# A change to a kernel

A Trainium2 kernel in raw Bass. Each change is traced through the code before it is run; then its result is given, and at the end why.

## The inputs

The reference program's inputs, by name, type and shape:

~~~text
x: float32 [4, 512, 512]
ctx_1024: float32 [4, 512, 256]
L0_xattn_in_proj_w: float32 [512, 256]
L0_xattn_conv_w: float32 [512, 4]
L0_xattn_conv_b: float32 [512]
L0_xattn_x_proj_w: float32 [48, 512]
L0_xattn_dt_proj_w: float32 [512, 16]
L0_xattn_dt_proj_b: float32 [512]
L0_xattn_A_log: float32 [512, 16]
L0_xattn_D: float32 [512]
L0_ffn_wa: float32 [512, 16]
L0_ffn_rg: float32 [16, 512, 256]
L0_ffn_rgb: float32 [16, 256]
L0_ffn_rw1: float32 [16, 512, 256]
L0_ffn_rb1: float32 [16, 256]
L0_ffn_rw2: float32 [16, 256, 512]
L0_ffn_rb2: float32 [16, 512]
L0_ffn_sg: float32 [2, 512, 256]
L0_ffn_sgb: float32 [2, 256]
L0_ffn_sw1: float32 [2, 512, 256]
L0_ffn_sb1: float32 [2, 256]
L0_ffn_sw2: float32 [2, 256, 512]
L0_ffn_sb2: float32 [2, 512]
~~~

## The kernel

This version passes the check below. Parts that the changes do not touch are left out, as marked.

~~~python
from contextlib import ExitStack
import concourse.bass as bass
from concourse import mybir
F32 = mybir.dt.float32
F32R = mybir.dt.float32r
I32 = mybir.dt.int32
U32 = mybir.dt.uint32
ALU = mybir.AluOpType
ACT = mybir.ActivationFunctionType
AX_X = mybir.AxisListType.X
P = 128
BANK = 512
B, L, D = 4, 512, 512
DM, DI, DS, DR, DC = 256, 512, 16, 16, 4
E, SH, F, TOPK = 16, 2, 256, 2
T = B * L
NT = T // P
LT = L // P
EC = DI // P
KC = D // P
MC = DM // P
FC = F // P
STEPS = B * DS
NBLK = (T * TOPK + E * (P - 1)) // P
SLOTS = 3
RING = 4
XD = DR + 2 * DS
EPS = 1e-5
def kernel_body(nc, x, ctx_t, in_proj_t, conv_w, conv_b, x_proj_t, dt_proj_t, dt_b,
                               a_log, d_skip, wa, r_up, r_b1, r_down, r_b2, s_up, s_bg, s_b1,
                               s_down, s_b2, out):
    xn_dram = nc.dram_tensor("xn_scratch", [T + P, D], F32, kind="Internal").ap()
    pair_dram = nc.dram_tensor("pair_of_slot", [NBLK * P, 2], F32, kind="Internal").ap()
    with ExitStack() as ctx:
        def sb(name, shape, dt=F32):
            return ctx.enter_context(nc.sbuf_tensor(name, shape, dt))
        def sem(name):
            return ctx.enter_context(nc.semaphore(name))
        ps = ctx.enter_context(nc.psum_tensor("ps", [P, 8, BANK], F32))
        r0 = sb("r0", [P, 10240])
        with ExitStack() as first:
            mem = first.enter_context(nc.sbuf_tensor("mem", [P, 3 * EC * T], F32))
            acc = first.enter_context(nc.sbuf_tensor("acc", [P, NT, DI], F32))
        split = sb("split", [P, 3 * EC * T])
        split_acc = sb("split_acc", [P, NT * DI])
        ru, rd, rt = (mem[:, i * EC * T:(i + 1) * EC * T] for i in range(3))
        split_u, split_d, split_t = (split[:, i * EC * T:(i + 1) * EC * T] for i in range(3))
        def view(region, start, *shape):
            n = 1
            for s in shape:
                n *= s
            v = region[:, start:start + n]
            if len(shape) == 2:
                v = v.rearrange("p (a b) -> p a b", b=shape[1])
            if len(shape) == 3:
                v = v.rearrange("p (a b c) -> p a b c", b=shape[1], c=shape[2])
            return v
        ctx_sb = view(rt, 0, MC, T)
        inp_sb = view(rt, MC * T, MC, DI)
# ... lines 60 to 68 left out
        PROJ_BANK = DT_BANK = (0, 1, 4, 5)
        TURN_BANK = (6, 7, 2, 3)
# ... lines 71 to 73 left out
        SIDE, LAST = LT - 2, LT - 1
        SUMS = (LT - 1) + (LT - 2)
        PRODS = 1 + 2
        PAIRS = STEPS // 2
        BPAIRS = DS // 2
# ... lines 79 to 81 left out
        SIDE_BANK = (4, 5, 6, 7)
        x_head, x_rest = (tuple(view(split_d, (2 * i + part) * KC * L, KC, L) for i in range(2)) for part in range(2))
        sup_raw = view(ru, SH * KC * 2 * F, SH, KC * 2 * F).rearrange("p s (k f) -> p s k f", k=KC)
        sup_head, sup_rest = (view(split_u, part * SH * KC * 2 * F, SH, KC * 2 * F).rearrange("p s (k f) -> p s k f", k=KC)
                              for part in range(2))
        sdown_raw = view(rt, SH * FC * D, SH, FC * D).rearrange("p s (c d) -> p s c d", c=FC)
        sdown_head, sdown_rest = (view(split_t, part * SH * FC * D, SH, FC * D).rearrange("p s (c d) -> p s c d", c=FC)
                                  for part in range(2))
        sy_raw = view(rt, 2 * SH * FC * D + SH * FC * L, SH * FC, L)
        sy_head, sy_rest = (view(split_t, 2 * SH * FC * D + part * SH * FC * L, SH * FC, L) for part in range(2))
        def one_pass(ap):
            return ap.bitcast(F32R)
        UP = KC * 2 * F
        up_w = view(r0, 0, SLOTS, UP)
        b1_w = view(r0, SLOTS * UP, SLOTS, 2 * F)
        xg = view(r0, 10240 - RING * D, RING, D)
        B2_AT = EC * T - E // 2 * D
        UPS_AT = B2_AT + E * D
        LATE_AT = UPS_AT + 2 * 2 * UP
        down_w = view(mem, 0, SLOTS, FC * D).rearrange("p s (c d) -> p s c d", c=FC)
        hb = view(mem, SLOTS * FC * D, 2, 2 * F)
        b2_all = view(mem, B2_AT, E, D)
        up_head, up_rest = (tuple(view(split, UPS_AT + (2 * half + part) * UP, KC, 2 * F) for half in range(2)) for part in range(2))
        xg_head, xg_rest = (view(split, LATE_AT + part * 2 * D, 2, D) for part in range(2))
        hy_head, hy_rest = (view(split, LATE_AT + 4 * D + part * 2 * F, 2, F) for part in range(2))
        hg = view(mem, LATE_AT + 4 * D + 4 * F, 2, F)
        hy = view(mem, LATE_AT + 4 * D + 6 * F, 2, F)
        dw_head, dw_rest = (view(split_acc, part * RING * FC * D, RING, FC * D) for part in range(2))
        ident = sb("ident", [P, P])
        before = sb("before", [P, P])
        ones = sb("ones", [P, P])
        xproj_sb = sb("xproj_sb", [P, EC, XD])
        dtproj_sb = sb("dtproj_sb", [DR, DI])
        convw_sb = sb("convw_sb", [P, EC, DC])
        convb_sb = sb("convb_sb", [P, EC])
        dtb_sb = sb("dtb_sb", [P, EC])
        dskip_sb = sb("dskip_sb", [P, EC])
        nega = sb("nega", [P, EC, DS])
        bc = sb("bc", [P, NT, XD])
        bcol = sb("bcol", [P, LT - 1, 2])
        wa_raw = sb("wa_raw", [P, KC, E])
        wa_rest = sb("wa_rest", [P, KC, E])
        wa_head = sb("wa_head", [P, KC, E])
        sbg_sb = sb("sbg_sb", [P, SH, FC])
        sb1_sb = sb("sb1_sb", [P, SH, FC])
# ... lines 127 to 170 left out
        blk_load = sb("blk_load", [P, NBLK], I32)
        blk_slot = sb("blk_slot", [P, NBLK], I32)
        pair_r = sb("pair_r", [NBLK, P, 2])
        ids = sb("ids", [P, NBLK], U32)
# ... lines 175 to 189 left out
        blkc_made blkm_made new_made run_made blocks_ready pair_made ids_stored ids_loaded idst_ready ids_ready
        base_stored pad_stored
        sh_ready sg_ready sy_ready syh_made syr_made suph_made supr_made sdh_made sdr_made wah_made war_made xr_made scores_ready scores_copied logits_copied so_ready so_added
        up_0 up_1 up_2 up_3 down_0 down_1 down_2 down_3 xg_0 xg_1 xg_2 xg_3 xgt_ready xgt_copied h_ready
        hb_ready hg_ready hy_ready hyt_ready hyt_copied hyr_made xgr_made uph_made upr_made_v upr_made_p dwh_made dwr_made o_ready yb_ready y_ready y_even y_odd
        """.split()
        S = {n: sem(n) for n in names}
        def tile(tensor, t):
            return tensor[:, bass.ds(t, 1)].rearrange("p o n -> p (o n)")
        def since(eng, semaphore, count):
            if not (isinstance(count, int) and count <= 0):
                eng.wait_ge(semaphore, count)
        def wait_apart(eng, semaphore, count):
            eng.wait_ge(semaphore, count)
            eng.sem_inc(S["waits_passed"], 1)
        def up_half(slot_j, which):
            return up_w[:, bass.ds(slot_j, 1), which * (UP // 2):(which + 1) * (UP // 2)].rearrange("p o (k f) -> p (o k) f", f=2 * F)
        block = ctx.enter_context(nc.Block())
        ds = bass.ds
        @block.sync
        def _(sp):
            s = S
            sp.dma_start(inp_sb, in_proj_t).then_inc(s["loaded_first"], 16)
            sp.dma_start(convw_sb[:], conv_w).then_inc(s["loaded_first"], 16)
            sp.dma_start(convb_sb[:], conv_b).then_inc(s["loaded_first"], 16)
            for b in range(B):
                sp.dma_start(ctx_sb[:, :, b * L:(b + 1) * L], ctx_t[:, :, b * L:(b + 1) * L]).then_inc(s[f"ctx_{b}"], 16)
            sp.dma_start(xproj_sb[:], x_proj_t).then_inc(s["loaded_scan"], 16)
            sp.dma_start(dtproj_sb[:], dt_proj_t).then_inc(s["loaded_scan"], 16)
            sp.dma_start(dtb_sb[:], dt_b).then_inc(s["loaded_scan"], 16)
            sp.dma_start(dskip_sb[:], d_skip).then_inc(s["loaded_scan"], 16)
            sp.dma_start(nega[:], a_log).then_inc(s["loaded_scan"], 16)
# ... lines 222 to 246 left out
            def load(weights, r_weights, loaded, j, r):
                e = sp.value_load(blk_e[0:1, ds(j, 1)], min_val=0, max_val=E - 1)
                new = sp.value_load(blk_load[0:1, ds(j, 1)], min_val=0, max_val=1)
                slot_j = sp.value_load(blk_slot[0:1, ds(j, 1)], min_val=0, max_val=SLOTS - 1)
                sp.dma_start(weights[:, ds(slot_j, 1)], r_weights[ds(e, 1)].rearrange("e p n -> p e n"), cond=new).then_inc(s[f"{loaded}_{r}"], 16)
                if loaded == "down":
                    sp.dma_start(b1_w[:, ds(slot_j, 1)], r_b1[ds(e, 1)].unsqueeze(0).to_broadcast([P, 1, 2 * F]),
                                 cond=new).then_inc(s[f"down_{r}"], 16)
            def load_up(j, r):
                if not isinstance(j, int) or j >= SLOTS:
                    wait_apart(sp, s["upr_made_v"], j - SLOTS + 1)
                    wait_apart(sp, s["upr_made_p"], j - SLOTS + 1)
                load(up_w, r_up, "up", j, r)
            def load_down(j, r):
                if not isinstance(j, int) or j >= SLOTS:
                    wait_apart(sp, s["dwr_made"], j - SLOTS + 1)
                    wait_apart(sp, s["hb_ready"], j - SLOTS + 1)
                load(down_w, r_down, "down", j, r)
            for j in range(SLOTS):
                load_up(j, j)
            sp.wait_ge(s["sh_ready"], SH * FC * (B - 1))
# ... lines 268 to 289 left out
        def _(pool):
# ... lines 291 to 319 left out
            def less_lost(b):
                pool.wait_ge(s["lost_made"], b + 1)
                pool.wait_ge(s["relu_made"], EC * (b + 1))
                d = delta[:, :, b * L:(b + 1) * L]
                pool.tensor_tensor(d, d, e_abs[:, b % 2], ALU.subtract).then_inc(s["relu_less"], 1)
            def delta_u(b):
                pool.wait_ge(s["delta_ready"], b + 1)
                pool.wait_ge(s["xd_ready"], b + 1)
                pool.wait_ge(s["dskip_made"], EC * (b + 1))
                pool.tensor_tensor(u[:, b], delta[:, :, b * L:(b + 1) * L], u[:, b], ALU.mult).then_inc(s["du_made"], 1)
            def rstd_first(b):
                pool.wait_ge(s["ln1_var"], b + 1)
                since(pool, s["gate_ready"], EC * b)
                pool.tensor_tensor(rstd[:], var_eps[:], minus_half[:], ALU.pow).then_inc(s["ln1_rstd"], 1)
# ... lines 334 to 343 left out
            def columns(b, step_pair):
                q = b * BPAIRS + step_pair
                since(pool, s["dbut_ready"], LAST * 2 * q)
                pool.tensor_copy(bcol[:], bc[:, b * LT:b * LT + LAST, ds(2 * step_pair + DR, 2)]).then_inc(s["bcol_ready"], 1)
            def turned_products(b, n, half, step_pair):
                k = b * DS + n
                if half == 0:
                    wait_apart(pool, s["bcol_ready"], b * BPAIRS + step_pair + 1)
                if not (isinstance(k, int) and k < 2):
                    wait_apart(pool, s["dbu_ready"], EC * (k - 1))
                for lt in range(LAST):
                    pool.tensor_scalar(dbu_t[:, half, lt], du_t[:, b * LT + lt], bcol[:, lt, half:half + 1],
                                       1.0, ALU.mult, ALU.mult).then_inc(s["dbut_ready"], 1)
            def add_even(b, step_pair):
                q = b * BPAIRS + step_pair
                wait_apart(pool, s["prod_made"], PRODS * q + 1)
                since(pool, s["prod_added"], PRODS * q)
                pool.tensor_tensor(acc[:, b * LT + LAST], acc[:, b * LT + LAST], prod[0], ALU.add).then_inc(s["prod_added"], 1)
            def add_odd(b, step_pair):
                q = b * BPAIRS + step_pair
                wait_apart(pool, s["prod_made"], PRODS * q + 2)
                if isinstance(step_pair, int) and step_pair == 0:
                    since(pool, s["side_added"], b)
                    pool.tensor_copy(side, prod[1]).then_inc(s["prod_added"], 1)
                else:
                    since(pool, s["prod_added"], PRODS * (q - 1) + 2)
                    pool.tensor_tensor(side, side, prod[1], ALU.add).then_inc(s["prod_added"], 1)
                wait_apart(pool, s["prod_made"], PRODS * q + 3)
                since(pool, s["prod_added"], PRODS * q + 1)
                pool.tensor_tensor(acc[:, b * LT + LAST], acc[:, b * LT + LAST], prod[2], ALU.add).then_inc(s["prod_added"], 1)
            def add_side(b):
                pool.wait_ge(s["mac_done"], SUMS * (b + 1) * BPAIRS)
                pool.wait_ge(s["prod_added"], PRODS * (b + 1) * BPAIRS)
                pool.tensor_tensor(acc[:, b * LT + SIDE], acc[:, b * LT + SIDE], side, ALU.add).then_inc(s["side_added"], 1)
# ... lines 378 to 415 left out
            def rstd_second(b):
                pool.wait_ge(s["ln2_var"], b + 1)
                pool.tensor_tensor(rstd2[:], var_eps2[:], minus_half[:], ALU.pow).then_inc(s["ln2_rstd"], 1)
            def base(b):
                for lt in range(LT):
                    t = b * LT + lt
                    pool.wait_ge(s["xn_ready"], t + 1)
                    pool.tensor_tensor(acc[:, t], acc[:, t], xn[b % 2][:, lt], ALU.add).then_inc(s["base_xn"], 1)
                    pool.wait_ge(s["base_xn"], t + 1)
                    pool.tensor_tensor(acc[:, t], acc[:, t], sb2_sb[:, 0], ALU.add).then_inc(s["base_ready"], 1)
            def rest(to, value, head, made):
                pool.tensor_tensor(one_pass(to), value, head, ALU.subtract).then_inc(s[made], 1)
            pool.wait_ge(s["wah_made"], 1)
            rest(wa_rest[:], wa_raw[:], wa_head[:], "war_made")
# ... lines 430 to 450 left out
            for k in range(TOPK):
                for t in range(NT):
                    pool.indirect_dma_start(out=pair_dram, out_offset=bass.IndirectOffsetOnAxis(slot[:, k, t:t + 1], 0),
                                            in_=pair[:, k, t, :], in_offset=None).then_inc(s["ids_stored"], 16)
            def store_base(t):
                pool.wait_ge(s["so_added"], t + 1)
                pool.dma_start(out[t * P:(t + 1) * P, :], acc[:, t]).then_inc(s["base_stored"], 16)
            for t in range(NT - LT):
                store_base(t)
            pool.wait_ge(s["ids_ready"], 1)
            pool.wait_ge(s["xn_even_stored"], 16 * NT // 2)
            pool.wait_ge(s["xn_odd_stored"], 16 * NT // 2)
            pool.wait_ge(s["pad_stored"], 16 * 2)
            def fetch(j):
                pool.indirect_dma_start(out=xg[:, j % RING], out_offset=None, in_=xn_dram,
                                        in_offset=bass.IndirectOffsetOnAxis(ids[:, j:j + 1], 0)).then_inc(
                                            s[f"xg_{j % RING}"], 16)
            def rest_of_up(j):
                slot_j = pool.value_load(blk_slot[0:1, j:j + 1], min_val=0, max_val=SLOTS - 1)
                pool.wait_ge(s["uph_made"], 2 * j + 2)
                pool.tensor_tensor(one_pass(up_rest[j % 2][:, KC // 2:KC]), up_half(slot_j, 1), up_head[j % 2][:, KC // 2:KC],
                                   ALU.subtract).then_inc(s["upr_made_p"], 1)
            for j in range(RING):
                fetch(j)
            rest_of_up(0)
            for t in range(NT - LT, NT):
                store_base(t)
            pool.wait_ge(s["ids_ready"], 2)
            pool.wait_ge(s["base_stored"], 16 * NT)
            BEHIND = 4
            for i in range(NBLK + BEHIND):
                if 0 < i < NBLK:
                    rest_of_up(i)
                if i + RING < NBLK:
                    pool.wait_ge(s["xgt_ready"], i + 1)
                    fetch(i + RING)
# ... lines 487 to 490 left out
                if j > 0:
                    pool.wait_ge(s["y_even" if j % 2 else "y_odd"], 16 * ((j + 1) // 2))
                pool.indirect_dma_start(out=out, out_offset=bass.IndirectOffsetOnAxis(ids[:, j:j + 1], 0),
                                        in_=y_sb[:, j % 2], in_offset=None, compute_op=ALU.add).then_inc(
                                            s["y_odd" if j % 2 else "y_even"], 16)
# ... lines 496 to 498 left out
        def _(act):
# ... lines 500 to 506 left out
            def last_tap(i):
                act.wait_ge(s["proj_ready"], i + 1)
                since(act, s["u_ready"], i - 3)
                act.activation(conv[:, i % 4], ps[:, PROJ_BANK[i % 4]], ACT.Identity, bias=convb_sb[:, i % EC:i % EC + 1],
                               scale=convw_sb[:, i % EC, DC - 1:DC]).then_inc(s["conv_first"], 1)
            def silu(i):
                b, ec = i // EC, i % EC
                act.wait_ge(s["conv_done"], i + 1)
                act.activation(u[:, b, ec], conv[:, i % 4], ACT.Silu).then_inc(s["u_ready"], 1)
            def copy_x_dbl(b):
                act.wait_ge(s["xd_ready"], b + 1)
                act.copy(x_dbl[0:XD, b], ps[0:XD, 2]).then_inc(s["xd_copied"], 1)
            def copy_bc(b):
                act.wait_ge(s["bc_ready"], b + 1)
                act.copy(bc[:, b * LT:(b + 1) * LT].rearrange("p t c -> p (t c)"),
                         ps[:, 3, 0:LT * XD]).then_inc(s["bc_copied"], 1)
            def copy_d_u(t):
                act.wait_ge(s["dsk_ready"], t + 1)
                act.copy(acc[:, t], ps[:, 6 + t % 2]).then_inc(s["dsk_copied"], 1)
            def copies(b, part):
                if part == 1:
                    copy_x_dbl(b)
                    copy_d_u(LT * b)
                if part == 2:
                    copy_d_u(LT * b + 1)
                    copy_bc(b)
                if part == 3:
                    copy_d_u(LT * b + 2)
                    copy_d_u(LT * b + 3)
# ... lines 536 to 543 left out
            def exponential(b):
                since(act, s["relu_less"], b - 1)
                for ec in range(EC):
                    act.wait_ge(s["dt_ready"], b * EC + ec + 1)
                    act.activation(e_abs[:, b % 2, ec], ps[:, DT_BANK[ec]], ACT.Abs,
                                   bias=dtb_sb[:, ec:ec + 1]).then_inc(s["abs_made"], 1)
                act.wait_ge(s["abs_made"], EC * (b + 1))
                act.activation(e_abs[:, b % 2], e_abs[:, b % 2], ACT.Exp, scale=-1.0).then_inc(s["exp_made"], 1)
            def logarithm(b):
                act.wait_ge(s["lost_made"], b + 1)
                act.activation(one_e[:, b % 2], one_e[:, b % 2], ACT.Ln).then_inc(s["ln_made"], 1)
            def copy_du(b):
                for lt in range(0, LT, 2):
                    t = b * LT + lt
                    act.wait_ge(s["dut_ready"], t + 1)
                    act.copy(du_t[:, t], ps[:, TURN_BANK[lt]]).then_inc(s["dut_copied_a"], 1)
            exponential(0)
            exponential(1)
# ... lines 562 to 575 left out
            def decays(k, half):
                for ec in range(EC):
                    since(act, s["state_ready"], EC * (k - 2) + ec + 1)
                    act.activation(decay[:, half, ec, 1:L], delta[:, ec, ds((k // DS) * L + 1, L - 1)], ACT.Exp,
                                   scale=nega[:, ec, ds(k % DS, 1)]).then_inc(s["decay_ready"], 1)
            def turned_product(k, half):
                t = (k // DS) * LT + LAST
                since(act, s["dbu_ready"], EC * (k - 1))
                act.activation(dbu_t[:, half, LAST], tile(du_t, t), ACT.Copy,
                               scale=tile(bc, t)[:, ds(k % DS + DR, 1)]).then_inc(s["dbut_made_a"], 1)
            def product(q, which):
                odd, lt = ((0, LAST), (1, SIDE), (1, LAST))[which]
                k = 2 * q + odd
                t = (k // DS) * LT + lt
                since(act, s["prod_added"], PRODS * (q - 1) + which + 1)
                act.wait_ge(s["st_ready"], LT * k + lt + 1)
                act.activation(prod[which], ps[:, 4 + lt], ACT.Copy,
                               scale=tile(bc, t)[:, ds(k % DS + DR + DS, 1)]).then_inc(s["prod_made"], 1)
            turned_product(0, 0)
            decays(0, 0)
# ... lines 596 to 619 left out
            def gates(b):
                act.wait_ge(s["ln1_ready"], b + 1)
                since(act, s["gt_ready"], LT * b)
                for ec in range(EC):
                    act.activation(gate[:, ec], xb[b % 2][:, ec], ACT.Silu, bias=shift[:, ec:ec + 1],
                                   scale=rstd[:, ec:ec + 1]).then_inc(s["gate_ready"], 1)
            def turn_normed(b):
                for lt in range(LT):
                    t = b * LT + lt
                    act.wait_ge(s["xnt_ready"], t + 1)
                    if b >= 2:
                        act.wait_ge(s["sh_ready"], SH * FC * (b - 1))
                        act.wait_ge(s["scores_ready"], b - 1)
                    act.copy(one_pass(x_head[b % 2][:, :, lt * P:(lt + 1) * P]), ps[:, SIDE_BANK[lt]].rearrange(
                        "p (k n) -> p k n", n=P)).then_inc(s["xnt_copied"], 1)
            def gelu(i):
                q = i % (SH * FC)
                act.wait_ge(s["sh_ready"], i + 1)
                since(act, s["sy_ready"], i - 1)
                act.activation(sg[:, i % 2], ps[:, 2 * (i % 2)], ACT.Gelu,
                               bias=sbg_sb[:, q // FC, q % FC:q % FC + 1]).then_inc(s["sg_ready"], 1)
            def hidden_heads(i):
                q = i % (SH * FC)
                act.wait_ge(s["sy_ready"], i + 1)
                act.copy(one_pass(sy_head[:, q]), sy_raw[:, q]).then_inc(s["syh_made"], 1)
            def copy_scores(b):
                act.wait_ge(s["scores_ready"], b + 1)
                if b == 1:
                    act.wait_ge(s["side_added"], B)
                since(act, s["logits_ready"], LT * (b - 1))
                act.copy(scores[b % 2], ps[0:E, SIDE_BANK[1]]).then_inc(s["scores_copied"], 1)
            def copy_logits(first, last):
                act.wait_ge(s["logits_ready"], LT * (last + 1))
                act.copy(aff[:, first * LT:(last + 1) * LT].rearrange("p t e -> p (t e)"),
                         ps[:, SIDE_BANK[0], first * LT * E:(last + 1) * LT * E]).then_inc(s["logits_copied"], 1)
            act.preload_act_table(ACT.Silu)
            act.wait_ge(s["loaded_shared"], 16 * 5)
            act.copy(one_pass(wa_head[:]), wa_raw[:]).then_inc(s["wah_made"], 1)
            product(PAIRS - 1, 0)
            act.wait_ge(s["st_ready"], LT * (STEPS - 1))
# ... lines 660 to 662 left out
            act.wait_ge(s["dbu_ready"], EC * STEPS)
            act.copy(one_pass(sup_head[:, 0]), sup_raw[:, 0]).then_inc(s["suph_made"], 1)
            act.copy(one_pass(sup_head[:, 1]), sup_raw[:, 1]).then_inc(s["suph_made"], 1)
            turn_normed(0)
            gates(1)
            act.wait_ge(s["loaded_sdown"], 16)
            act.copy(one_pass(sdown_head), sdown_raw).then_inc(s["sdh_made"], 1)
            act.wait_ge(s["prod_added"], PRODS * PAIRS)
            gelu(0)
# ... lines 672 to 709 left out
            def turn_tokens(j, half):
                act.wait_ge(s["xgt_ready"], j + 1)
                since(act, s["h_ready"], j - 1)
                act.copy(one_pass(xg_head[:, half]), ps[:, 4 + half]).then_inc(s["xgt_copied"], 1)
            def hidden_gate(j, half):
                act.wait_ge(s["hb_ready"], j + 1)
                act.activation(hg[:, half], hb[:, half, 0:F], ACT.Gelu).then_inc(s["hg_ready"], 1)
            def turn_hidden(j, half):
                act.wait_ge(s["hyt_ready"], j + 1)
                act.copy(one_pass(hy_head[:, half]), ps[:, 2 + half, 0:F]).then_inc(s["hyt_copied"], 1)
            def up_heads(j, r, round_):
                slot_j = act.value_load(blk_slot[0:1, ds(j, 1)], min_val=0, max_val=SLOTS - 1)
                if not isinstance(j, int) or j >= 2:
                    wait_apart(act, s["h_ready"], j - 1)
                wait_apart(act, s[f"up_{r}"], 16 * (round_ + 1))
                for which in range(2):
                    act.copy(one_pass(up_head[r % 2][:, which * (KC // 2):(which + 1) * (KC // 2)]), up_half(slot_j, which)).then_inc(s["uph_made"], 1)
            def down_heads(j, r, round_):
                slot_j = act.value_load(blk_slot[0:1, ds(j, 1)], min_val=0, max_val=SLOTS - 1)
                if not isinstance(j, int) or j >= RING:
                    wait_apart(act, s["o_ready"], j - RING + 1)
                wait_apart(act, s[f"down_{r}"], 2 * 16 * (round_ + 1))
                act.copy(one_pass(dw_head[:, r]), down_w[:, ds(slot_j, 1)].rearrange("p o c d -> p (o c d)")).then_inc(s["dwh_made"], 1)
            def block_result(j, half, pair):
                act.wait_ge(s["yb_ready"], j + 1)
                if not (isinstance(pair, int) and pair <= 0):
                    wait_apart(act, s["y_odd" if half else "y_even"], 16 * pair)
                act.activation(y_sb[:, half], yb[:, half], ACT.Copy, scale=row_w[:, ds(j, 1)]).then_inc(s["y_ready"], 1)
            def step(j, round_, r):
                hidden_gate(j, r % 2)
                if not isinstance(j, int) or j + 2 < NBLK:
                    up_heads(j + 2, (r + 2) % RING, round_ + (r + 2) // RING)
                if not isinstance(j, int) or j + 1 < NBLK:
                    down_heads(j + 1, (r + 1) % RING, round_ + (r + 1) // RING)
                if not isinstance(j, int) or j >= 2:
                    block_result(j - 2, r % 2, (RING // 2) * round_ + (r - 2) // 2)
                turn_hidden(j, r % 2)
                if not isinstance(j, int) or j + 3 < NBLK:
                    turn_tokens(j + 3, (r + 1) % 2)
            up_heads(0, 0, 0)
# ... lines 750 to 766 left out
        def _(dve):
# ... lines 768 to 778 left out
            def one_and_lost(b):
                e_b, one_b = e_abs[:, b % 2], one_e[:, b % 2]
                dve.wait_ge(s["exp_made"], b + 1)
                if b < 2:
                    dve.wait_ge(s["dsk_ready"], LT * (B - 2 + b + 1))
                else:
                    dve.wait_ge(s["delta_ready"], b - 1)
                dve.tensor_scalar(one_b, e_b, 1.0, None, ALU.add).then_inc(s["onep_made"], 1)
                dve.wait_ge(s["onep_made"], b + 1)
                dve.scalar_tensor_tensor(out=e_b, in0=one_b, scalar=-1.0, in1=e_b, op0=ALU.add,
                                         op1=ALU.subtract).then_inc(s["lost_made"], 1)
            def relu(b):
                for ec in range(EC):
                    dve.wait_ge(s["abs_made"], b * EC + ec + 1)
                    dve.tensor_scalar(delta[:, ec, b * L:(b + 1) * L], ps[:, DT_BANK[ec]], dtb_sb[:, ec:ec + 1], 0.0,
                                      ALU.add, ALU.max).then_inc(s["relu_made"], 1)
            def add_logarithm(b):
                d = delta[:, :, b * L:(b + 1) * L]
                dve.wait_ge(s["ln_made"], b + 1)
                dve.wait_ge(s["relu_less"], b + 1)
                dve.tensor_tensor(d, one_e[:, b % 2], d, ALU.add).then_inc(s["delta_ready"], 1)
            def delta_u(b):
                dve.wait_ge(s["delta_ready"], b + 1)
                dve.wait_ge(s["xd_ready"], b + 1)
                dve.wait_ge(s["dskip_made"], EC * (b + 1))
                dve.tensor_tensor(u[:, b], delta[:, :, b * L:(b + 1) * L], u[:, b], ALU.mult).then_inc(s["du_last"], 1)
# ... lines 805 to 817 left out
            def copy_du(b):
                for lt in range(1, LT, 2):
                    t = b * LT + lt
                    dve.wait_ge(s["dut_ready"], t + 1)
                    dve.tensor_copy(du_t[:, t], ps[:, TURN_BANK[lt]]).then_inc(s["dut_copied_v"], 1)
# ... lines 823 to 845 left out
            def scans(k, half):
                since(dve, s["st_ready"], LT * (k - 1))
                for ec in range(0, EC, 2):
                    dve.wait_ge(s["decay_ready"], EC * k + ec + 2)
                    dve.wait_ge(s["dbu_ready"], EC * k + ec + 2)
                    dve.tensor_tensor_scan(state[:, half, ec:ec + 2].rearrange("p e l -> p (e l)"),
                                           decay[:, half, ec:ec + 2].rearrange("p e l -> p (e l)"),
                                           ps[:, ec:ec + 2].rearrange("p e l -> p (e l)"), 0.0, ALU.mult,
                                           ALU.add).then_inc(s["state_ready"], 2)
            def sums(q, odd):
                k = 2 * q + odd
                first = SUMS * q + (LAST if odd else 0)
                since(dve, s["mac_done"], first)
                for lt in range(SIDE if odd else LAST):
                    t = (k // DS) * LT + lt
                    dve.wait_ge(s["st_ready"], LT * k + lt + 1)
                    dve.scalar_tensor_tensor(
                        out=tile(acc, t), in0=ps[:, 4 + lt], scalar=tile(bc, t)[:, ds(k % DS + DR + DS, 1)],
                        in1=tile(acc, t), op0=ALU.mult, op1=ALU.add).then_inc(s["mac_done"], 1)
# ... lines 865 to 891 left out
            def normed(b):
                dve.wait_ge(s["ln2_aggr"], LT * (b + 1))
                dve.tensor_scalar(var_eps2[:], meanvar2[:, :, 1], EPS, None, ALU.add).then_inc(s["ln2_var"], 1)
                dve.wait_ge(s["ln2_rstd"], b + 1)
                if b >= 2:
                    dve.wait_ge(s["xn_odd_stored" if b % 2 else "xn_even_stored"], 16 * LT * (b // 2))
                    dve.wait_ge(s["xnt_ready"], LT * (b - 1))
                    dve.wait_ge(s["base_xn"], LT * (b - 1))
                for lt in range(LT):
                    dve.tensor_scalar(xn[b % 2][:, lt], acc[:, b * LT + lt], meanvar2[:, lt, 0:1], rstd2[:, lt:lt + 1],
                                      ALU.subtract, ALU.mult).then_inc(s["xn_ready"], 1)
            def token_rests(b):
                for lt in range(LT):
                    t = b * LT + lt
                    dve.wait_ge(s["xnt_copied"], t + 1)
                    cols = slice(lt * P, (lt + 1) * P)
                    dve.tensor_tensor(one_pass(x_rest[b % 2][:, :, cols]), ps[:, SIDE_BANK[lt]].rearrange("p (k n) -> p k n", n=P),
                                      x_head[b % 2][:, :, cols], ALU.subtract).then_inc(s["xr_made"], 1)
            def hidden_rests(i):
                q = i % (SH * FC)
                dve.wait_ge(s["syh_made"], i + 1)
                dve.tensor_tensor(one_pass(sy_rest[:, q]), sy_raw[:, q], sy_head[:, q], ALU.subtract).then_inc(s["syr_made"], 1)
            def hidden_shared(i):
                q = i % (SH * FC)
                dve.wait_ge(s["sg_ready"], i + 1)
                since(dve, s["so_ready"], LT * (i // (SH * FC)))
                dve.scalar_tensor_tensor(out=sy_raw[:, q], in0=ps[:, 2 * (i % 2) + 1],
                                         scalar=sb1_sb[:, q // FC, q % FC:q % FC + 1], in1=sg[:, i % 2],
                                         op0=ALU.add, op1=ALU.mult).then_inc(s["sy_ready"], 1)
            def add_shared(b, tiles):
                for lt in tiles:
                    t = b * LT + lt
                    dve.wait_ge(s["so_ready"], t + 1)
                    dve.wait_ge(s["base_ready"], t + 1)
                    dve.tensor_tensor(acc[:, t], ps[:, 6 + lt % 2], acc[:, t], ALU.add).then_inc(s["so_added"], 1)
            def pick_experts():
# ... lines 928 to 941 left out
                dve.wait_ge(s["hot_made"], TOPK)
                dve.tensor_tensor(one_pass(member[:]), hot[:, 0], hot[:, 1], ALU.add).then_inc(s["member_made"], 1)
            def weigh_pairs():
                dve.tensor_tensor(wsum[:], top[:, :, 0], top[:, :, 1], ALU.add).then_inc(s["wsum_made"], 1)
                dve.wait_ge(s["wsum_made"], 1)
                dve.reciprocal(wsum[:], wsum[:]).then_inc(s["wsum_made"], 1)
                dve.wait_ge(s["wsum_made"], 2)
                dve.tensor_copy(pair[:, :, :, 0], tok_f[:].unsqueeze(1).to_broadcast([P, TOPK, NT])).then_inc(s["pair_made"], 1)
                for k in range(TOPK):
                    dve.tensor_tensor(pair[:, k, :, 1], top[:, :, k], wsum[:], ALU.mult).then_inc(s["weights_ready"], 1)
# ... lines 952 to 1041 left out
            list_blocks()
            hidden_rests(8)
            hidden_rests(9)
            hidden_shared(10)
            hidden_rests(10)
            hidden_shared(11)
            hidden_rests(11)
            add_shared(2, every)
            for i in range(12, 16):
                hidden_shared(i)
                hidden_rests(i)
            dve.wait_ge(s["idst_ready"], 1)
            dve.tensor_copy(ids[:], ps[:, SIDE_BANK[0], 0:NBLK]).then_inc(s["ids_ready"], 1)
            dve.tensor_copy(row_w[:], ps[:, SIDE_BANK[0], NBLK:2 * NBLK]).then_inc(s["ids_ready"], 1)
            dve.wait_ge(s["blocks_ready"], 2)
            def rest_of_up(j, half):
                slot_j = dve.value_load(blk_slot[0:1, ds(j, 1)], min_val=0, max_val=SLOTS - 1)
                dve.wait_ge(s["uph_made"], 2 * j + 1)
                dve.tensor_tensor(one_pass(up_rest[half][:, 0:KC // 2]), up_half(slot_j, 0), up_head[half][:, 0:KC // 2],
                                  ALU.subtract).then_inc(s["upr_made_v"], 1)
            rest_of_up(0, 0)
            add_shared(3, every)
            def rest_of_tokens(j, half):
                dve.wait_ge(s["xgt_copied"], j + 1)
                dve.tensor_tensor(one_pass(xg_rest[:, half]), ps[:, 4 + half], xg_head[:, half], ALU.subtract).then_inc(s["xgr_made"], 1)
            def hidden_bias(j, half):
                slot_j = dve.value_load(blk_slot[0:1, ds(j, 1)], min_val=0, max_val=SLOTS - 1)
                dve.wait_ge(s["dwh_made"], j + 1)
                dve.wait_ge(s["h_ready"], j + 1)
                dve.tensor_tensor(hb[:, half], ps[:, half], tile(b1_w, slot_j), ALU.add).then_inc(s["hb_ready"], 1)
            def hidden(j, half):
                since(dve, s["hyt_ready"], j - 1)
                dve.wait_ge(s["hg_ready"], j + 1)
                dve.wait_ge(s["hb_ready"], j + 1)
                dve.tensor_tensor(hy[:, half], hg[:, half], hb[:, half, F:2 * F], ALU.mult).then_inc(s["hy_ready"], 1)
            def add_bias(j, half):
                e = dve.value_load(blk_e[0:1, ds(j, 1)], min_val=0, max_val=E - 1)
                since(dve, s["y_ready"], j - 1)
                dve.wait_ge(s["o_ready"], j + 1)
                dve.tensor_tensor(yb[:, half], ps[:, 6 + half], tile(b2_all, e), ALU.add).then_inc(s["yb_ready"], 1)
            def rest_of_hidden(j, half):
                dve.wait_ge(s["hyt_copied"], j + 1)
                dve.tensor_tensor(one_pass(hy_rest[:, half]), ps[:, 2 + half, 0:F], hy_head[:, half], ALU.subtract).then_inc(s["hyr_made"], 1)
            def rest_of_down(j, r):
                slot_j = dve.value_load(blk_slot[0:1, ds(j, 1)], min_val=0, max_val=SLOTS - 1)
                dve.wait_ge(s["dwh_made"], j + 1)
                dve.tensor_tensor(one_pass(dw_rest[:, r]), down_w[:, ds(slot_j, 1)].rearrange("p o c d -> p (o c d)"),
                                  dw_head[:, r], ALU.subtract).then_inc(s["dwr_made"], 1)
            def step(j, r):
                hidden_bias(j, r % 2)
                if not isinstance(j, int) or j >= 1:
                    rest_of_hidden(j - 1, (r - 1) % 2)
                if not isinstance(j, int) or j + 2 < NBLK:
                    rest_of_tokens(j + 2, r % 2)
                hidden(j, r % 2)
                if not isinstance(j, int) or j >= 2:
                    add_bias(j - 2, r % 2)
                if not isinstance(j, int) or j + 2 < NBLK:
                    rest_of_up(j + 2, r % 2)
                rest_of_down(j, r)
            rest_of_tokens(0, 0)
            rest_of_tokens(1, 1)
            rest_of_up(1, 1)
            for j in range(RING):
                if j == 2:
                    dve.wait_ge(s["loaded_b2"], 16 * 2)
                step(j, j)
            with dve.Fori(1, (NBLK - 2) // RING) as jj:
                for r in range(RING):
                    step(RING * jj + r, r)
            for j in range((NBLK - 2) // RING * RING, NBLK):
                step(j, j % RING)
            rest_of_hidden(NBLK - 1, (NBLK - 1) % 2)
            for j in range(NBLK - 2, NBLK):
                add_bias(j, j % 2)
        @block.tensor
        def _(pe):
            s = S
            def project_in(b):
                pe.wait_ge(s[f"ctx_{b}"], 16)
                for ec in range(EC):
                    i = b * EC + ec
                    since(pe, s["conv_done"], i - 3)
                    for mc in range(MC):
                        mm = pe.matmul(ps[:, PROJ_BANK[i % 4]], inp_sb[:, mc, ec * P:(ec + 1) * P],
                                       ctx_sb[:, mc, b * L:(b + 1) * L], start=(mc == 0), stop=(mc == MC - 1))
                    mm.then_inc(s["proj_ready"], 1)
# ... lines 1129 to 1148 left out
            def project_dt(b):
                pe.wait_ge(s["xd_copied"], b + 1)
                for ec in range(EC):
                    since(pe, s["relu_made"], EC * (b - 1) + ec + 1)
                    pe.matmul(ps[:, DT_BANK[ec]], dtproj_sb[:, ec * P:(ec + 1) * P], x_dbl[0:DR, b],
                              start=True, stop=True).then_inc(s["dt_ready"], 1)
# ... lines 1155 to 1187 left out
            def products(k, half):
                pe.wait_ge(s["dbut_ready"], LAST * (k + 1))
                pe.wait_ge(s["dbut_made_a"], k + 1)
                for ec in range(EC):
                    since(pe, s["state_ready"], EC * (k - 1) + ec + 1)
                    for lt in range(LT):
                        mm = pe.transpose(ps[:, ec, lt * P:(lt + 1) * P], dbu_t[:, half, lt, ec * P:(ec + 1) * P], ident[:])
                    mm.then_inc(s["dbu_ready"], 1)
# ... lines 1196 to 1219 left out
            def turn_gates(b):
                pe.wait_ge(s["gate_ready"], EC * (b + 1))
                since(pe, s["xr_made"], LT * b)
                since(pe, s["logits_copied"], b - 1)
                if b == 2:
                    pe.wait_ge(s["so_added"], LT)
                for lt in range(LT):
                    for ec in range(EC):
                        mm = pe.transpose(ps[:, SIDE_BANK[lt], ec * P:(ec + 1) * P], gate[:, ec, lt * P:(lt + 1) * P], ident[:])
                    mm.then_inc(s["gt_ready"], 1)
            def turn_normed(b):
                if b in (1, 2):
                    pe.wait_ge(s["logits_copied"], b)
                if b == 3:
                    pe.wait_ge(s["scores_copied"], b)
                for lt in range(LT):
                    pe.wait_ge(s["xn_ready"], b * LT + lt + 1)
                    for kc in range(KC):
                        mm = pe.transpose(ps[:, SIDE_BANK[lt], kc * P:(kc + 1) * P], xn[b % 2][:, lt, kc * P:(kc + 1) * P], ident[:])
                    mm.then_inc(s["xnt_ready"], 1)
            def split_product(to, operands, first=True, last=True):
                n = len(operands)
                for i, (l_head, l_rest, r_head, r_rest) in enumerate(operands):
                    pe.matmul(to, one_pass(l_head), one_pass(r_head), start=(first and i == 0), stop=False)
                    pe.matmul(to, one_pass(l_head), one_pass(r_rest), start=False, stop=False)
                    mm = pe.matmul(to, one_pass(l_rest), one_pass(r_head), start=False,
                                   stop=(last and i == n - 1))
                return mm
            def logits(b):
                pe.wait_ge(s["xr_made"], LT * (b + 1))
                if b + 1 < B:
                    pe.wait_ge(s["gated"], LT * (b + 2))
                split_product(ps[0:E, SIDE_BANK[1]],
                              [(wa_head[:, kc], wa_rest[:, kc], x_head[b % 2][:, kc], x_rest[b % 2][:, kc])
                               for kc in range(KC)]).then_inc(s["scores_ready"], 1)
            def turn_logits(b):
                pe.wait_ge(s["scores_copied"], b + 1)
                if b == 2:
                    pe.wait_ge(s["xr_made"], LT * B)
                for lt in range(LT):
                    t = b * LT + lt
                    pe.transpose(ps[:, SIDE_BANK[0], t * E:(t + 1) * E], scores[b % 2][:, lt * P:(lt + 1) * P],
                                 ident[0:E, 0:E]).then_inc(s["logits_ready"], 1)
            def up_shared(i):
                b, q = i // (SH * FC), i % (SH * FC)
                e, fc = q // FC, q % FC
                since(pe, s["supr_made"], e + 1 if b == 0 else 0)
                pe.wait_ge(s["xr_made"], LT * (b + 1))
                since(pe, s["sy_ready"], i - 1)
                for part in range(2):
                    col = part * F + fc * P
                    mm = split_product(ps[:, 2 * (i % 2) + part],
                                       [(sup_head[:, e, kc, col:col + P], sup_rest[:, e, kc, col:col + P],
                                         x_head[b % 2][:, kc], x_rest[b % 2][:, kc]) for kc in range(KC)])
                mm.then_inc(s["sh_ready"], 1)
# ... lines 1275 to 1290 left out
            def count_and_rank():
                pe.wait_ge(s["member_made"], 1)
                for t in range(NT):
                    mm = pe.matmul(ps[:, SIDE_BANK[0], 0:E], one_pass(ones[:]), one_pass(member[:, t]), start=(t == 0), stop=(t == NT - 1))
                mm.then_inc(s["count_ready"], 1)
                pe.matmul(ps[:, SIDE_BANK[1], 0:NT * E], one_pass(before[:]), one_pass(member[:].rearrange("p t e -> p (t e)")), start=True, stop=False)
                for t in range(NT - 1):
                    mm = pe.matmul(ps[:, SIDE_BANK[1], (t + 1) * E:NT * E], one_pass(ones[:]),
                                   one_pass(member[:, t:t + 1]).to_broadcast([P, NT - 1 - t, E]), start=False, stop=(t == NT - 2))
                mm.then_inc(s["rank_ready"], 1)
# ... lines 1301 to 1350 left out
            pe.wait_ge(s["ids_ready"], 2)
            pe.wait_ge(s["so_added"], NT)
            def turn_tokens(j, r, round_):
                pe.wait_ge(s[f"xg_{r}"], 16 * (round_ + 1))
                since(pe, s["xgr_made"], j - 1)
                for kc in range(KC):
                    mm = pe.transpose(ps[:, 4 + r % 2, kc * P:(kc + 1) * P], xg[:, r, kc * P:(kc + 1) * P], ident[:])
                mm.then_inc(s["xgt_ready"], 1)
            def up(j, r):
                pe.wait_ge(s["xgr_made"], j + 1)
                pe.wait_ge(s["upr_made_v"], j + 1)
                pe.wait_ge(s["upr_made_p"], j + 1)
                since(pe, s["hb_ready"], j - 1)
                h = r % 2
                mm = split_product(ps[:, h], [(xg_head[:, h, kc * P:(kc + 1) * P], xg_rest[:, h, kc * P:(kc + 1) * P],
                                               up_head[h][:, kc], up_rest[h][:, kc]) for kc in range(KC)])
                mm.then_inc(s["h_ready"], 1)
            def turn_hidden(j, r):
                pe.wait_ge(s["hy_ready"], j + 1)
                since(pe, s["hyr_made"], j - 1)
                for fc in range(FC):
                    mm = pe.transpose(ps[:, 2 + r % 2, fc * P:(fc + 1) * P], hy[:, r % 2, fc * P:(fc + 1) * P], ident[:])
                mm.then_inc(s["hyt_ready"], 1)
            def down(j, r):
                pe.wait_ge(s["hyr_made"], j + 1)
                pe.wait_ge(s["dwr_made"], j + 1)
                since(pe, s["yb_ready"], j - 1)
                mm = split_product(ps[:, 6 + r % 2],
                                   [(hy_head[:, r % 2, fc * P:(fc + 1) * P], hy_rest[:, r % 2, fc * P:(fc + 1) * P],
                                     dw_head[:, r, fc * D:(fc + 1) * D], dw_rest[:, r, fc * D:(fc + 1) * D])
                                    for fc in range(FC)])
                mm.then_inc(s["o_ready"], 1)
            def step(j, round_, r):
                up(j + 1, (r + 1) % RING)
                turn_hidden(j, r)
                if not isinstance(j, int) or j + 3 < NBLK:
                    turn_tokens(j + 3, (r + 3) % RING, round_ + (r + 3) // RING)
                if not isinstance(j, int) or j >= 1:
                    down(j - 1, (r - 1) % RING)
            turn_tokens(0, 0, 0)
# ... lines 1391 to 1406 left out
def _columns(v, n):
    return v.reshape(n, P).T
def _rows(w, n):
    import numpy as np
    w = w.reshape(*w.shape[:-2], n, P, w.shape[-1])
    return np.swapaxes(w, -3, -2)
def kernel(**inputs):
    import numpy as np
# ... lines 1415 to 1441 left out
    for name, a in laid.items():
        a = np.ascontiguousarray(a)
        arrays[f"in_{name}"] = a
        args.append(nc.dram_tensor(f"in_{name}", a.shape, mybir.dt.from_np(a.dtype), kind="ExternalInput").ap())
    out = nc.dram_tensor("out", [T + P, D], F32, kind="ExternalOutput").ap()
# ... lines 1447 to 1450 left out
~~~

## The check

Each version is built for the chip and then run in the instruction-level simulator with its race detector on. The run must end, and the outputs must be finite and agree with the reference within bounds. A version can fail by a data race, a semaphore race, a deadlock, NaN or inf, wrong values, a read of memory that it has not written, or a refusal by the build. The simulator fills memory that was never written with NaN and refuses most reads of bytes that still belong to an earlier tile. The race detector takes semaphore waits and drains, with what follows from them, as order. Queue order serves between TensorE's matmuls and transposes, except in the row-tile case below; on another engine it does not order a compute instruction's write after an earlier compute instruction's read, whatever the distance. It also counts as data races, when nothing orders them, two engines on one PSUM bank and 32-partition quadrant, reads included; two matmuls from different row tiles of one tiling mode into one bank and quadrant; and two Pool instructions in which different Q7 cores both read or both write the same 16 partitions, the cores being counted from each operand's start partition. A wait on an engine's compute instruction covers its earlier compute instructions. Most reads of SBUF or PSUM bytes last written under another tensor's name are refused, padding included.

## Change 1, to the kernel above

~~~diff
--- before.py
+++ after.py
@@ -101,7 +101,8 @@
         down_w = view(mem, 0, SLOTS, FC * D).rearrange("p s (c d) -> p s c d", c=FC)
         hb = view(mem, SLOTS * FC * D, 2, 2 * F)
         b2_all = view(mem, B2_AT, E, D)
-        up_head, up_rest = (tuple(view(split, UPS_AT + (2 * half + part) * UP, KC, 2 * F) for half in range(2)) for part in range(2))
+        up_head, up_rest = (view(split, UPS_AT, 2, 2, UP)[:, :, part] for part in range(2))
+        up_part = (slice(0, 4 * UP // 8), slice(4 * UP // 8, UP))
         xg_head, xg_rest = (view(split, LATE_AT + part * 2 * D, 2, D) for part in range(2))
         hy_head, hy_rest = (view(split, LATE_AT + 4 * D + part * 2 * F, 2, F) for part in range(2))
         hg = view(mem, LATE_AT + 4 * D + 4 * F, 2, F)
@@ -202,8 +203,8 @@
         def wait_apart(eng, semaphore, count):
             eng.wait_ge(semaphore, count)
             eng.sem_inc(S["waits_passed"], 1)
-        def up_half(slot_j, which):
-            return up_w[:, bass.ds(slot_j, 1), which * (UP // 2):(which + 1) * (UP // 2)].rearrange("p o (k f) -> p (o k) f", f=2 * F)
+        def up_raw(slot_j, which):
+            return up_w[:, bass.ds(slot_j, 1), up_part[which]].rearrange("p o n -> p (o n)")
         block = ctx.enter_context(nc.Block())
         ds = bass.ds
         @block.sync
@@ -468,7 +469,7 @@
             def rest_of_up(j):
                 slot_j = pool.value_load(blk_slot[0:1, j:j + 1], min_val=0, max_val=SLOTS - 1)
                 pool.wait_ge(s["uph_made"], 2 * j + 2)
-                pool.tensor_tensor(one_pass(up_rest[j % 2][:, KC // 2:KC]), up_half(slot_j, 1), up_head[j % 2][:, KC // 2:KC],
+                pool.tensor_tensor(one_pass(up_rest[:, j % 2, up_part[1]]), up_raw(slot_j, 1), up_head[:, j % 2, up_part[1]],
                                    ALU.subtract).then_inc(s["upr_made_p"], 1)
             for j in range(RING):
                 fetch(j)
@@ -723,7 +724,7 @@
                     wait_apart(act, s["h_ready"], j - 1)
                 wait_apart(act, s[f"up_{r}"], 16 * (round_ + 1))
                 for which in range(2):
-                    act.copy(one_pass(up_head[r % 2][:, which * (KC // 2):(which + 1) * (KC // 2)]), up_half(slot_j, which)).then_inc(s["uph_made"], 1)
+                    act.copy(one_pass(up_head[:, r % 2, up_part[which]]), up_raw(slot_j, which)).then_inc(s["uph_made"], 1)
             def down_heads(j, r, round_):
                 slot_j = act.value_load(blk_slot[0:1, ds(j, 1)], min_val=0, max_val=SLOTS - 1)
                 if not isinstance(j, int) or j >= RING:
@@ -1054,18 +1055,18 @@
             dve.tensor_copy(ids[:], ps[:, SIDE_BANK[0], 0:NBLK]).then_inc(s["ids_ready"], 1)
             dve.tensor_copy(row_w[:], ps[:, SIDE_BANK[0], NBLK:2 * NBLK]).then_inc(s["ids_ready"], 1)
             dve.wait_ge(s["blocks_ready"], 2)
-            def rest_of_up(j, half):
-                slot_j = dve.value_load(blk_slot[0:1, ds(j, 1)], min_val=0, max_val=SLOTS - 1)
+            def slot_of(j):
+                return dve.value_load(blk_slot[0:1, ds(j, 1)], min_val=0, max_val=SLOTS - 1)
+            def rest_of_up(j, half, slot_j):
                 dve.wait_ge(s["uph_made"], 2 * j + 1)
-                dve.tensor_tensor(one_pass(up_rest[half][:, 0:KC // 2]), up_half(slot_j, 0), up_head[half][:, 0:KC // 2],
+                dve.tensor_tensor(one_pass(up_rest[:, half, up_part[0]]), up_raw(slot_j, 0), up_head[:, half, up_part[0]],
                                   ALU.subtract).then_inc(s["upr_made_v"], 1)
-            rest_of_up(0, 0)
+            rest_of_up(0, 0, slot_of(0))
             add_shared(3, every)
             def rest_of_tokens(j, half):
                 dve.wait_ge(s["xgt_copied"], j + 1)
                 dve.tensor_tensor(one_pass(xg_rest[:, half]), ps[:, 4 + half], xg_head[:, half], ALU.subtract).then_inc(s["xgr_made"], 1)
-            def hidden_bias(j, half):
-                slot_j = dve.value_load(blk_slot[0:1, ds(j, 1)], min_val=0, max_val=SLOTS - 1)
+            def hidden_bias(j, half, slot_j):
                 dve.wait_ge(s["dwh_made"], j + 1)
                 dve.wait_ge(s["h_ready"], j + 1)
                 dve.tensor_tensor(hb[:, half], ps[:, half], tile(b1_w, slot_j), ALU.add).then_inc(s["hb_ready"], 1)
@@ -1082,13 +1083,15 @@
             def rest_of_hidden(j, half):
                 dve.wait_ge(s["hyt_copied"], j + 1)
                 dve.tensor_tensor(one_pass(hy_rest[:, half]), ps[:, 2 + half, 0:F], hy_head[:, half], ALU.subtract).then_inc(s["hyr_made"], 1)
-            def rest_of_down(j, r):
-                slot_j = dve.value_load(blk_slot[0:1, ds(j, 1)], min_val=0, max_val=SLOTS - 1)
+            def rest_of_down(j, r, slot_j):
                 dve.wait_ge(s["dwh_made"], j + 1)
                 dve.tensor_tensor(one_pass(dw_rest[:, r]), down_w[:, ds(slot_j, 1)].rearrange("p o c d -> p (o c d)"),
                                   dw_head[:, r], ALU.subtract).then_inc(s["dwr_made"], 1)
             def step(j, r):
-                hidden_bias(j, r % 2)
+                slot_j = slot_of(j)
+                if not isinstance(j, int) or j + 2 < NBLK:
+                    slot_next = slot_of(j + 2)
+                hidden_bias(j, r % 2, slot_j)
                 if not isinstance(j, int) or j >= 1:
                     rest_of_hidden(j - 1, (r - 1) % 2)
                 if not isinstance(j, int) or j + 2 < NBLK:
@@ -1097,11 +1100,11 @@
                 if not isinstance(j, int) or j >= 2:
                     add_bias(j - 2, r % 2)
                 if not isinstance(j, int) or j + 2 < NBLK:
-                    rest_of_up(j + 2, r % 2)
-                rest_of_down(j, r)
+                    rest_of_up(j + 2, r % 2, slot_next)
+                rest_of_down(j, r, slot_j)
             rest_of_tokens(0, 0)
             rest_of_tokens(1, 1)
-            rest_of_up(1, 1)
+            rest_of_up(1, 1, slot_of(1))
             for j in range(RING):
                 if j == 2:
                     dve.wait_ge(s["loaded_b2"], 16 * 2)
@@ -1363,7 +1366,8 @@
                 since(pe, s["hb_ready"], j - 1)
                 h = r % 2
                 mm = split_product(ps[:, h], [(xg_head[:, h, kc * P:(kc + 1) * P], xg_rest[:, h, kc * P:(kc + 1) * P],
-                                               up_head[h][:, kc], up_rest[h][:, kc]) for kc in range(KC)])
+                                               up_head[:, h, kc * 2 * F:(kc + 1) * 2 * F],
+                                               up_rest[:, h, kc * 2 * F:(kc + 1) * 2 * F]) for kc in range(KC)])
                 mm.then_inc(s["h_ready"], 1)
             def turn_hidden(j, r):
                 pe.wait_ge(s["hy_ready"], j + 1)
~~~

### Trace

**Step 1. Hunks in order.**
1. `up_head, up_rest` become two views of `view(split, UPS_AT, 2, 2, UP)[:, :, part]` instead of tuples; `up_part` is a new pair of slices.
2. `up_half` becomes `up_raw`, which reads `up_w` (in `r0`) as one flat row.
3. Pool's `rest_of_up` uses the new indexing; it signals `upr_made_p`.
4. ACT's `up_heads` uses the new indexing; it signals `uph_made`.
5. DVE gets `slot_of`. `rest_of_up`, `hidden_bias` and `rest_of_down` take `slot_j` as an argument.
6. DVE's `step` loads `slot_j` and `slot_next` at its head.
7. The prologue calls `rest_of_up(0, ...)` and `rest_of_up(1, ...)` pass `slot_of(0)` and `slot_of(1)`.
8. PE's `up` slices columns `kc * 2 * F:(kc + 1) * 2 * F` instead of indexing `kc`.

**Step 2. Do the new views land on the old words?** KC = 4 and F = 256, so UP = 4·512 = 2048. The old offset was `UPS_AT + (2 * half + part) * UP`. The new view takes n = 2·2·2048 = 8192 words from UPS_AT, rearranged as "p (a b c) -> p a b c" with b = 2 and c = 2048. Element (half, part, n) sits at half·4096 + part·2048 + n, which is the same place.
`[:, :, part]` leaves shape [P, 2, 2048] with steps 4096 and 1. The generator yields head for part 0 and rest for part 1, matching the unpacking. The end is UPS_AT + 8192 = LATE_AT, because `LATE_AT = UPS_AT + 2 * 2 * UP`, so `xg_head` is untouched. The base is the handle `split`, as before, so the tensor name of these bytes does not change.

**Step 3. The split point.** `4 * UP // 8` = 1024, so part 0 is columns 0..1023 and part 1 is 1024..2047. The old halves were k = 0, 1 (0..1023) and k = 2, 3 (1024..2047). These are the same sets, disjoint and covering all of UP.

**Step 4. Is `up_raw` well formed?** `up_w` is [P, 3, 2048]. `up_w[:, ds(slot_j, 1), up_part[which]]` is [P, 1, 1024], with o stepping 2048 and counting 1. Does merging (o n) fail because the o step is 2048 while n spans 1024? With a count of 1 the step is never taken, so the merged dim has step 1 and count 1024. The old form merged (o k) with k = 2 at step 512, where o also stepped 2048 against a span of 1024, so the same kind of merge was built already. Start words are slot·2048 and slot·2048 + 1024, inside `up_w`'s 6144.

**Step 5. Operand shapes and engines.** ACT: output `up_head[:, r % 2, up_part[which]]` is [P, 1024] and input [P, 1024]. DVE and Pool: all three operands are [P, 1024], fp32, unit step, SBUF, starting at partition 0. No operand is in PSUM, so Pool is legal. The fp32-to-float32r `one_pass` keeps the element width. All inputs start in quadrant 0, so the different-quadrant condition that the Trainium skill's VectorE page gives does not arise.

**Step 6. PE operands.** `up_head[:, h, kc * 512:(kc + 1) * 512]` is [P, 512] at half·4096 + kc·512, the address of the old `[h][:, kc]`. At kc = 3 it covers 1536..2047. The output `ps[:, h]` is 512 fp32, one bank, as the Trainium skill's PSUM page allows. Contraction is still 128 partitions and the accumulation flags in `split_product` are unaltered.

**Step 7. Parity.** ACT is called with (r + 2) % 4, DVE with half = r % 2 for block j + 2, Pool with j % 2, and PE with h = r % 2 where r is (j + 1) % 4 for block j + 1. For block 5: ACT has r = 1, index 1; Pool 1; DVE in step 3 half 1; PE in step 4 passes r = 1. All agree.

**Step 8. The DVE slots by hand.** NBLK = (4096 + 2032) // 128 = 47.
- Step 0: `slot_j` = slot of 0, `slot_next` = slot of 2. `hidden_bias(0)` uses 0, `rest_of_up(2, 0, slot_next)` uses 2, `rest_of_down(0)` uses 0. These are the values loaded inside before.
- Loop: 45 // 4 = 11, so jj runs 1..10 and j 4..43. j + 2 is at most 45, within NBLK.
- Tail: j = 44 loads 46. For j = 45 and 46 the guard skips both the load and the use, so no unbound or stale `slot_next` is used.

**Step 9. Can a held value be overwritten by a later load?** `slot_j` now lives across `slot_next`, the `e` load in `add_bias` and several waits. Bass warns of values built straight from a register that is later rewritten. Here each value comes from its own `value_load`, and no line rewrites one. The printed SP `load` already holds `e`, `new` and `slot_j` together before its DMAs. DVE loads per step fall from four to three, so a body of four steps has 12 rather than 16, though `slot_j` and `slot_next` live longer.

**Step 10. Are the early loads ordered after the writing of `blk_slot`?** The writing lines are in the partly left out `list_blocks`, so they are not traced. The first `slot_of(0)` still follows `dve.wait_ge(s["blocks_ready"], 2)`, and every other load follows it on the same queue. The table is indexed by all j there, so reading j + 2 sooner needs no further producer visible in the printed lines.

**Step 11. Did the removed loads order anything?** They sat between DVE instructions, so the overwrites need their own waits.
- `hb[half]` by `hidden_bias(j)` after DVE's read in `hidden(j - 2)`: it waits `h_ready` j + 1. PE issues `up(j)` after `turn_hidden(j - 2)`, which waits `hy_ready` j − 1. Ordered.
- `up_rest` by `rest_of_up(j + 2)` after PE's `up(j)`: the same `h_ready` wait, earlier in the step. Ordered.
- `dw_rest[:, r]` by `rest_of_down(j)` after `down(j - 4)`: `dwh_made` j + 1 follows ACT's `o_ready` j − 3. Ordered.
- `hy[half]`: `hyt_ready` j − 1 covers the transpose of j − 2.

None leaned on a load.

**Step 12. Cross-engine counts.** ACT increments `uph_made` twice per block. DVE waits 2j + 1 (part 0) and Pool 2j + 2 (part 1), matching the order `for which in range(2)`. SP reloads a slot after both `upr_made_v` and `upr_made_p` reach j − 2. ACT overwrites `up_head` after `h_ready` j − 1, which covers block j − 2's product and, through `up`'s waits on both rest counts, the two subtracts' reads. No wait was removed or added, so no new cycle arises.

**Step 13. Leftover names.** `up_half` and the tuple indexing have no remaining use in the printed lines.

**Step 14. Weighing.** No fault was found: addresses, counts and waits are those of the earlier version. The riskiest new access is `rest_of_up(j + 2, r % 2, slot_next)` with its index loaded at the head of the step; `slot_next = slot_of(j + 2)` under the same guard closes it. The remaining doubt is the builder's handling of the longer-held values. The forecast is a pass.

Verdict before the run: it passes the check (chance of passing: 94 in 100).

### Result

The version passed the check.

## Why change 1 passed

A near version failed with a data race:

~~~text
RaceCondition: Single-core race (core 0)
WRITE(split) without proper synchronization with prior op READ(split) which is PE instruction #3025, but this WRITE is only synchronized with PE instructions through #3010.
Prior Instruction I-8429 :  PE Matmult out=[dt.float32@ps_set+3584:[[4096, 128], [1, 512]]] in=[dt.float32r@split_set+16384:[[24576, 128], [1, 512]], dt.float32r@split_set+22656:[[24576, 128], [1, 128]]] start_tensor_calc=False stop_tensor_calc=False tile_size=(128, 128) tile_position=(0, 0) 
[cut]
~~~

From that version to this one:

~~~diff
--- before.py
+++ after.py
@@ -102,5 +102,5 @@
         hb = view(mem, SLOTS * FC * D, 2, 2 * F)
         b2_all = view(mem, B2_AT, E, D)
-        up_head, up_rest = (view(split, UPS_AT + part * 2 * UP, 2, UP) for part in range(2))
+        up_head, up_rest = (view(split, UPS_AT, 2, 2, UP)[:, :, part] for part in range(2))
         up_part = (slice(0, 4 * UP // 8), slice(4 * UP // 8, UP))
         xg_head, xg_rest = (view(split, LATE_AT + part * 2 * D, 2, D) for part in range(2))
~~~

The risk is which old bytes block 0 lands on. UPS_AT is 12288 and UP 2048, so `view(split, UPS_AT, 2, 2, UP)[:, :, part]` puts half 0's head at 12288 and rest at 14336, and half 1's from 16384. `split_t` starts at 16384, and its first 2048 words are `sdown_head`.

DVE writes part 0 of block 0's rest before `add_shared(3, every)`, while the shared down products may still run. Words 14336 to 16383 held `x_rest[1]`, last read by `up_shared(15)`; `hidden_shared(15)` waits `sg_ready` 16, which follows `sh_ready` 16. Half 1's rest comes after `add_shared(3, every)`, whose last `so_ready` wait is 16.

The near version's `UPS_AT + part * 2 * UP` moved half 0's rest to 16384. The message's PE read has its moving operand at 16384, that is `sdown_head`, its stationary operand at 22656 (`sy_rest`, columns from 128) and its output at 3584, bank 7: a shared down product. The writer is cut off; likely it is DVE's `rest_of_up(0, 0, slot_of(0))`, whose part 0 covers 16384 to 17407, while Pool's part starts at 17408. The deciding rule is the checker's, shown by the message: a write needs semaphore order after an earlier read on another engine.

On a chip. No chip run of this version is shown, and a pass in the simulator leaves that open.

The trace in hindsight. The forecast was right. Step 2 decided it: it showed every head and rest at its old address, so the earlier ordering still applies. It checked only the neighbour `xg_head` and never asked what `split_d` and `split_t` hold there, so the real hazard was closed by identity and not named; step 14 ranked `slot_next` as riskiest instead. Step 10 left the writing of `blk_slot` to the left-out `list_blocks`. The pass settles that, and step 9's doubt about longer-held register values, for the simulator only.

To carry over. When head and rest buffers laid over older data are regrouped, work out the word address of each half and check that the half written first avoids bytes whose old readers are awaited only later, here `sdown_head` before `add_shared(3, every)`.
